# A change to a kernel

A Trainium2 kernel in raw Bass for eight cores. Each change is traced through the code before it is run; then its result is given, and at the end why.

## The inputs

From the reference program:

~~~python
kernel_name = 'mk_seq_postln_d1_jaxref_1024_683f3a'
def setup_inputs(seed: int = 0):
    np.random.seed(seed)
    _w = jnp.asarray
    def _L0_attn_setup():
        import jax, jax.numpy as jnp
        import numpy as np
        DIM = 1024
        NUM_HEADS = 16
        NUM_KV_HEADS = 2
        HEAD_DIM = DIM // NUM_HEADS
        REPEATS = NUM_HEADS // NUM_KV_HEADS
        WINDOW = 256
        HALF = WINDOW // 2
        BATCH, SEQ = (2, 2048)
        key = jax.random.key(seed)
        ks = jax.random.split(key, 9)
        sc = 1.0 / np.sqrt(DIM)
        return {'x': jax.random.normal(ks[0], (BATCH, SEQ, DIM), jnp.float32), 'Wq': jax.random.normal(ks[1], (DIM, NUM_HEADS * HEAD_DIM), jnp.float32) * sc, 'bq': jax.random.normal(ks[2], (NUM_HEADS * HEAD_DIM,), jnp.float32) * 0.01, 'Wk': jax.random.normal(ks[3], (DIM, NUM_KV_HEADS * HEAD_DIM), jnp.float32) * sc, 'bk': jax.random.normal(ks[4], (NUM_KV_HEADS * HEAD_DIM,), jnp.float32) * 0.01, 'Wv': jax.random.normal(ks[5], (DIM, NUM_KV_HEADS * HEAD_DIM), jnp.float32) * sc, 'bv': jax.random.normal(ks[6], (NUM_KV_HEADS * HEAD_DIM,), jnp.float32) * 0.01, 'Wo': jax.random.normal(ks[7], (DIM, DIM), jnp.float32) * sc, 'bo': jax.random.normal(ks[8], (DIM,), jnp.float32) * 0.01}
    _L0_attn_in = _L0_attn_setup()
    def _L0_ffn_setup():
        import jax, jax.numpy as jnp
        import numpy as np
        DIM = 1024
        def _reference_tuple_inner(x, W_r, W_k, W_v, mu_r, mu_k):
            B, T, C = x.shape
            x_prev = jnp.concatenate([jnp.zeros((B, 1, C), x.dtype), x[:, :-1, :]], axis=1)
            xr = mu_r * x + (1.0 - mu_r) * x_prev
            xk = mu_k * x + (1.0 - mu_k) * x_prev
            r = jax.nn.sigmoid(jnp.einsum('btc,dc->btd', xr, W_r))
            k = jnp.einsum('btc,dc->btd', xk, W_k)
            k_act = jnp.square(jax.nn.relu(k))
            out = r * jnp.einsum('btc,dc->btd', k_act, W_v)
            new_state = x[:, -1, :]
            return (out, new_state)
        key = jax.random.key(seed)
        ks = jax.random.split(key, 6)
        B, T, C = (8, 2048, DIM)
        x = jax.random.normal(ks[0], (B, T, C), dtype=jnp.float32)
        s = 1.0 / np.sqrt(C)
        W_r = jax.random.uniform(ks[1], (C, C), jnp.float32, -s, s)
        W_k = jax.random.uniform(ks[2], (C, C), jnp.float32, -s, s)
        W_v = jax.random.uniform(ks[3], (C, C), jnp.float32, -s, s)
        mu_r = jax.random.uniform(ks[4], (C,), jnp.float32)
        mu_k = jax.random.uniform(ks[5], (C,), jnp.float32)
        return {'x': x, 'W_r': W_r, 'W_k': W_k, 'W_v': W_v, 'mu_r': mu_r, 'mu_k': mu_k}
    _L0_ffn_in = _L0_ffn_setup()
    _d = {
        "L0_attn_x": _L0_attn_in["x"],
        "L0_attn_Wq": _L0_attn_in["Wq"],
        "L0_attn_bq": _L0_attn_in["bq"],
        "L0_attn_Wk": _L0_attn_in["Wk"],
        "L0_attn_bk": _L0_attn_in["bk"],
        "L0_attn_Wv": _L0_attn_in["Wv"],
        "L0_attn_bv": _L0_attn_in["bv"],
        "L0_attn_Wo": _L0_attn_in["Wo"],
        "L0_attn_bo": _L0_attn_in["bo"],
        "L0_ffn_W_r": _L0_ffn_in["W_r"],
        "L0_ffn_W_k": _L0_ffn_in["W_k"],
        "L0_ffn_W_v": _L0_ffn_in["W_v"],
        "L0_ffn_mu_r": _L0_ffn_in["mu_r"],
        "L0_ffn_mu_k": _L0_ffn_in["mu_k"],
    }
    _x0 = _d["L0_attn_x"]
    _d["L0_attn_x"] = jax.random.normal(jax.random.fold_in(jax.random.key(seed), 1), (4, 4096, 1024), dtype=_x0.dtype)
    del _x0
    return _d
~~~

## The kernel

This version passes the check below. Lines that stand in the diff are not repeated here, as marked.

~~~python
import numpy as np
import concourse.bass as bass
import concourse.mybir as mybir
from concourse.bass_utils import run_bass_kernel_spmd
from contextlib import ExitStack
F32 = mybir.dt.float32
BF16 = mybir.dt.bfloat16
AF = mybir.ActivationFunctionType
ALU = mybir.AluOpType
D = 1024
KC = 8
B_ = 4
# ... lines 13 to 29 stand in the diff
        slot_units[n].append(len(units))
        units.append(u)
# ... lines 32 to 50 stand in the diff
            put(n, ("k", h, u[1]) if u[0] == "k" else (u[0], 2 * h + u[1], u[2]))
    return units, slot_units
UNITS, SLOT = plan_units()
INDEX = {u: k for k, u in enumerate(UNITS)}
BY_ACT = "KVqkr"
ACT_COUNT, DVE_COUNT = [], []
for _u in UNITS:
    ACT_COUNT.append((ACT_COUNT[-1] if ACT_COUNT else 0) + (_u[0] in BY_ACT))
    DVE_COUNT.append((DVE_COUNT[-1] if DVE_COUNT else 0) + (_u[0] not in BY_ACT))
def build_nc():
    nc = bass.Bass("TRN2", target_bir_lowering=False)
    st = ExitStack()
    def dram(name, shape, kind="ExternalInput"):
        return nc.dram_tensor(name, shape, F32, kind=kind)
    def sb(name, shape, dt=BF16):
        return st.enter_context(nc.sbuf_tensor(name, shape, dt))
    def sem(name):
        return st.enter_context(nc.semaphore(name))
    xt_in = [dram("xt%d" % g, [4, 128, 2, XW[g]]) for g in range(5)]
    xres = dram("xres", [NT * 128, D])
    wq_in = dram("wq", [4, 128, KC, 256])
    wk_in = dram("wk", [128, KC, 128])
    wv_in = dram("wv", [128, KC, 128])
    wo_in = dram("wo", [KC, 128, D])
    wr_in = dram("wr", [KC, 128, D])
    wkf_in = dram("wkf", [KC, 128, D])
# ... lines 77 to 83 stand in the diff
    bufq = sb("bufq", [128, KC, D])
    w16k = sb("w16k", [128, KC, 128])
    w16v = sb("w16v", [128, KC, 128])
    w16o = sb("w16o", [128, KC, D])
    w16r = sb("w16r", [128, KC, D])
    w16kf = sb("w16kf", [128, KC, D])
# ... lines 90 to 115 stand in the diff
    psc = st.enter_context(nc.psum_tensor("psc", [128, 4, 512], F32))
# ... lines 117 to 122 stand in the diff
    th = [bufq[:, 4 + 2 * h:6 + 2 * h, :].bitcast(F32).rearrange("p a b -> p (a b)") for h in range(2)]
    bq_s, bk_s, bv_s = cols[:, 0:8], cols[:, 8:9], cols[:, 9:10]
    m_lo, m_hi = cols[:, 10:11], cols[:, 11:12]
    mur_s, muk_s = cols[:, 12:20], cols[:, 20:28]
    d_cols, d_mask, d_ident, d_bo = sem("d_cols"), sem("d_mask"), sem("d_ident"), sem("d_bo")
    d_wk, d_wv, d_wo = sem("d_wk"), sem("d_wv"), sem("d_wo")
    d_wr, d_wkf, d_wvf = sem("d_wr"), sem("d_wkf"), sem("d_wvf")
    d_wq = [sem("d_wq%d" % j) for j in range(4)]
# ... lines 131 to 164 stand in the diff
            bank = u % 3
            if u >= 3:
                if UNITS[u - 3][0] in BY_ACT:
                    e.wait_ge(s_ea, ACT_COUNT[u - 3])
                else:
                    e.wait_ge(s_ed, DVE_COUNT[u - 3])
            if kind in "KV":
                w, w_sem = (w16k, d_wk) if kind == "K" else (w16v, d_wv)
                if kind == "K":
                    e.wait_ge(d_xt[a], 64)
                if a == 0:
                    e.wait_ge(w_sem, 16)
                for kc in range(KC):
                    mm = e.matmul(pm[:, bank, 0:XW[a]], w[:, kc, :], xt[:, a % 2, kc, 0:XW[a]],
                                  start=(kc == 0), stop=(kc == KC - 1))
            elif kind == "q":
                if a == 0 and b % 2 == 0:
                    e.wait_ge(d_wq[b // 2], 16)
                for kc in range(KC):
                    mm = e.matmul(pm[:, bank, 0:QHI[a] - QLO[a]],
                                  bufq[:, kc, 128 * b:128 * b + 128],
                                  xt[:, a % 2, kc, QLO[a]:QHI[a]],
# ... lines 187 to 201 stand in the diff
                    e.wait_ge(s_mix, 8 * a + 8)
                if a == 0 and b == 0:
                    e.wait_ge(d_wkf, 128)
                for j in range(2):
                    dc = 2 * b + j
                    for kc in range(KC):
                        mm = e.matmul(pm[:, bank, 256 * j:256 * j + 256],
                                      w16kf[:, kc, 128 * dc:128 * dc + 128],
                                      xk[a % 2][:, kc, :],
                                      start=(kc == 0), stop=(kc == KC - 1))
            elif kind == "r":
                if a == 0 and b == 0:
                    e.wait_ge(d_wr, 128)
                for kc in range(KC):
                    mm = e.matmul(pm[:, bank, :],
                                  xr[(a // 2) % 2][:, kc, 128 * (a % 2):128 * (a % 2) + 128],
                                  w16r[:, kc, 512 * b:512 * b + 512],
                                  start=(kc == 0), stop=(kc == KC - 1))
            else:
                if a % 2 == 0 and b == 0:
                    e.wait_ge(s_ka, 4 * (a // 2) + 4)
                if a == 0 and b == 0:
                    e.wait_ge(d_wvf, 128)
                for kc in range(KC):
                    mm = e.matmul(pm[:, bank, :],
                                  kact[(a // 2) % 2][:, kc, 128 * (a % 2):128 * (a % 2) + 128],
# ... lines 228 to 248 stand in the diff
        e.wait_ge(d_mask, 16)
# ... lines 250 to 278 stand in the diff
            if kind not in BY_ACT:
                return
            src = pm[:, u % 3, :]
            e.wait_ge(s_mm, u + 1)
# ... lines 283 to 354 stand in the diff
                             bias=st1[:, tau % 2, 9:10]).then_inc(s_y, 1)
            for t in range(2):
                h, f = divmod(n - F0 - 10 - 2 * t, 12)
                if f == 0 and 0 <= h < NH:
                    r = 2 * h + t
# ... lines 360 to 366 stand in the diff
                if f == 0 and 0 <= h < NH:
                    r = 2 * h + t
                    e.wait_ge(s_ln2, r + 1)
                    e.activation(zb[:, r % 2, :], zb[:, r % 2, :], AF.Identity,
# ... lines 371 to 398 stand in the diff
                return
            src = pm[:, u % 3, :]
            e.wait_ge(s_mm, u + 1)
            if kind == "o":
                z = zx[:, a % 2, 512 * b:512 * b + 512]
                if b == 0:
                    e.wait_ge(d_xres[a % 2], 16 * (a // 2 + 1))
                    if a >= 2:
                        e.wait_ge(s_ln1, a - 1)
                e.scalar_tensor_tensor(z, src, 1.0, z, ALU.mult, ALU.add,
                                       accum_out=st1[:, a % 2, b:b + 1]).then_inc(s_ed, 1)
            else:
                e.wait_ge(s_ea, ACT_COUNT[INDEX[("r", a, b)]])
                if a >= 2 and b == 0:
                    e.wait_ge(d_out[a % 2], 16 * (a // 2))
                e.scalar_tensor_tensor(zb[:, a % 2, 512 * b:512 * b + 512],
                                       th[a % 2][:, 512 * b:512 * b + 512], 1.0, src,
                                       ALU.add, ALU.mult).then_inc(s_ed, 1)
                if b == 1:
                    if a >= 2:
                        e.wait_ge(s_ln2, a - 1)
                    e.wait_ge(s_ed, DVE_COUNT[u])
                    e.scalar_tensor_tensor(zb[:, a % 2, :], zb[:, a % 2, :], 0.5,
                                           qy[:, a + 1, :, :].rearrange("p a b -> p (a b)"),
                                           ALU.mult, ALU.add,
                                           accum_out=st2[:, a % 2, 0:1]).then_inc(s_z2, 1)
        def shift_diff(h):
            par = h % 2
            e.wait_ge(d_yT[par], 16 * (2 * (h // 2) + 2 + par))
            if h == 0:
                e.wait_ge(d_yT[1], 16)
                e.wait_ge(s_mm, INDEX[("q", 4, 7)] + 1)
            e.tensor_copy(yT[:, par, :, 15:16], yT[:, 1 - par, :, 271:272]).then_inc(s_pc, 1)
            if h >= 2:
                e.wait_ge(s_mm, INDEX[("r", 2 * (h - 2) + 1, 1)] + 1)
            e.wait_ge(s_pc, h + 1)
            e.tensor_tensor(xr[par][:, :, :], yT[:, par, :, 16:272], yT[:, par, :, 15:271],
                            ALU.subtract).then_inc(s_d, 1)
        def mix(h, c):
            par = h % 2
            if c == 0:
                e.wait_ge(s_d, h + 1)
            e.scalar_tensor_tensor(xk[par][:, c, :], xr[par][:, c, :], muk_s[:, c:c + 1],
# ... lines 442 to 460 stand in the diff
            if 0 <= h < NH and c < 8:
                if c == 0:
                    shift_diff(h)
                mix(h, c)
    def gpsimd(e):
        def x_piece(g, j):
            e.dma_start(xt[:, g % 2, 2 * j:2 * j + 2, 0:XW[g]], xt_in[g].ap()[j]).then_inc(d_xt[g], 16)
        def wq_piece(j):
            e.dma_start(bufq[:, :, 256 * j:256 * j + 256], wq_in.ap()[j]).then_inc(d_wq[j], 16)
        e.dma_start(w16k[:, :, :], wk_in.ap()).then_inc(d_wk, 16)
        for j in range(4):
            x_piece(0, j)
        wq_piece(0)
        e.dma_start(mask[:, :, :], mask_in.ap()).then_inc(d_mask, 16)
        e.dma_start(ident[:, :], ident_in.ap()).then_inc(d_ident, 16)
        e.wait_ge(d_xt[0], 64)
        wq_piece(1)
        e.wait_ge(d_wq[0], 16)
        e.dma_start(w16v[:, :, :], wv_in.ap()).then_inc(d_wv, 16)
        wq_piece(2)
        e.wait_ge(d_wq[1], 16)
        wq_piece(3)
        e.wait_ge(d_wq[2], 16)
        e.dma_start(bo16[:, :], bo_in.ap()).then_inc(d_bo, 16)
        def small(ins, s=s_p):
            nonlocal n_p
            n_p += 1
            ins.then_inc(s, 1)
            e.wait_ge(s_p, n_p)
        n_p = 0
        def layer_norm(stat, two, masked, done):
            total = stat[:, 0:1]
            if two:
                small(e.tensor_tensor(stat[:, 3:4], stat[:, 0:1], stat[:, 1:2], ALU.add))
                total = stat[:, 3:4]
            small(e.tensor_scalar(stat[:, 4:5], total, -1.0 / D, 0.0, ALU.mult, ALU.add))
            small(e.tensor_tensor(stat[:, 5:6], stat[:, 4:5], stat[:, 4:5], ALU.mult))
            small(e.tensor_scalar(stat[:, 6:7], stat[:, 2:3], 1.0 / D, 1e-5, ALU.mult, ALU.add))
            small(e.tensor_tensor(stat[:, 7:8], stat[:, 6:7], stat[:, 5:6], ALU.subtract))
            if masked:
                small(e.tensor_tensor(stat[:, 10:11], stat[:, 7:8], mhalf[:, :], ALU.pow))
                small(e.tensor_tensor(stat[:, 8:9], stat[:, 10:11], m_lo, ALU.mult))
            else:
                small(e.tensor_tensor(stat[:, 8:9], stat[:, 7:8], mhalf[:, :], ALU.pow))
# ... lines 505 to 519 stand in the diff
            if n < 4:
                x_piece(1, n)
            if 4 <= n < 12:
                e.dma_start(w16o[:, n - 4, :], wo_in.ap()[n - 4]).then_inc(d_wo, 16)
            if 12 <= n < 14:
                e.dma_start(zx[:, n - 12, :], xres.ap()[128 * (n - 12):128 * (n - 12) + 128, :]) \
                    .then_inc(d_xres[n - 12], 16)
            if 0 <= piece < 4:
                if piece == 0:
                    e.wait_ge(s_mm, INDEX[("q", 0, 7)] + 1)
                x_piece(2, piece)
            if 4 <= piece < 8:
                if piece == 4:
                    e.wait_ge(s_mm, INDEX[("q", 1, 7)] + 1)
                x_piece(3, piece - 4)
            if 8 <= piece < 16:
                e.dma_start(w16kf[:, piece - 8, :], wkf_in.ap()[piece - 8]).then_inc(d_wkf, 16)
            if 16 <= piece < 20:
                if piece == 16:
                    e.wait_ge(s_mm, INDEX[("q", 2, 7)] + 1)
                x_piece(4, piece - 16)
            if 20 <= piece < 28:
                e.dma_start(w16r[:, piece - 20, :], wr_in.ap()[piece - 20]).then_inc(d_wr, 16)
            if 28 <= piece < 36:
                e.dma_start(w16vf[:, piece - 28, :], wvf_in.ap()[piece - 28]).then_inc(d_wvf, 16)
            for t in range(2):
                h, f = divmod(n - F0 - 11 - 2 * t, 12)
                if f == 0 and 0 <= h < NH:
                    r = 2 * h + t
                    e.wait_ge(s_sq2, r + 1)
                    layer_norm(st2[:, r % 2, :], False, False, s_ln2)
    def sync(e):
# ... lines 552 to 569 stand in the diff
                e.wait_ge(d_yT[par], 16 * before)
# ... lines 571 to 581 stand in the diff
            h, f = divmod(n - F0 + 12, 12)
            if 0 <= h < NH and f in (0, 2):
                par = h % 2
                if h == 0 and f == 0:
                    y_transpose(0, 1, 128, 0)
                if f == 0 and h >= 1:
                    e.wait_ge(s_pc, h)
                y_transpose(2 * h + 1 + f // 2, par, 64 * f, 2 * (h // 2) + par + f // 2)
            for t in range(2):
                h, f = divmod(n - F0 - 13 - 2 * t, 12)
                if f == 0 and 0 <= h < NH:
                    r = 2 * h + t
                    e.wait_ge(s_o, r + 1)
                    if r >= 2:
                        e.wait_ge(d_out[r % 2], 16 * (r // 2))
                    e.dma_start(out.ap()[128 * r:128 * r + 128, :], zb[:, r % 2, :]) \
                        .then_inc(d_out[r % 2], 16)
        e.wait_ge(d_out[0], 16 * NH)
        e.wait_ge(d_out[1], 16 * NH)
    with nc.Block() as block:
        @block.sync
        def _(e):
            sync(e)
        @block.gpsimd
        def _(e):
            gpsimd(e)
        @block.tensor
        def _(e):
            tensor(e)
        @block.scalar
        def _(e):
            scalar(e)
        @block.vector
        def _(e):
            vector(e)
    st.close()
    nc.finalize()
    return nc
_NC_CACHE = None
def _get_nc():
    global _NC_CACHE
    if _NC_CACHE is None:
        _NC_CACHE = build_nc()
    return _NC_CACHE
def _by_chunks(w):
    return np.ascontiguousarray(w.reshape(KC, 128, w.shape[1]))
def _rows_first(w):
    n = w.shape[1]
    return np.ascontiguousarray(w.reshape(KC, 128, n).transpose(1, 0, 2))
def _host_inputs(L0_attn_x, L0_attn_Wq, L0_attn_bq, L0_attn_Wk, L0_attn_bk,
                 L0_attn_Wv, L0_attn_bv, L0_attn_Wo, L0_attn_bo,
                 L0_ffn_W_r, L0_ffn_W_k, L0_ffn_W_v, L0_ffn_mu_r, L0_ffn_mu_k):
    x = np.ascontiguousarray(np.asarray(L0_attn_x, dtype=np.float32))
# ... lines 635 to 642 stand in the diff
        wk=_rows_first(np.asarray(L0_attn_Wk, np.float32)),
        wv=_rows_first(np.asarray(L0_attn_Wv, np.float32)),
        wo=_by_chunks(np.asarray(L0_attn_Wo, np.float32)[order, :]),
        wr=_by_chunks(np.asarray(L0_ffn_W_r, np.float32).T),
        wkf=_by_chunks(np.asarray(L0_ffn_W_k, np.float32).T),
# ... lines 648 to 661 stand in the diff
        xT = np.ascontiguousarray(xp.T).reshape(KC, 128, XC).transpose(1, 0, 2)
        cols = np.zeros((128, 32), dtype=np.float32)
        cols[:, 0:8] = bq
        cols[:, 8] = np.asarray(L0_attn_bk, np.float32)
        cols[:, 9] = np.asarray(L0_attn_bv, np.float32)
        cols[:, 10] = 0.0 if h == 0 else 1.0
        cols[:, 11] = 1.0 if h == 0 else 0.0
        cols[:, 12:20] = np.asarray(L0_ffn_mu_r, np.float32).reshape(8, 128).T
        cols[:, 20:28] = np.asarray(L0_ffn_mu_k, np.float32).reshape(8, 128).T
        m = dict(shared)
# ... lines 672 to 678 stand in the diff
def kernel(**inputs):
    in_maps = _host_inputs(**inputs)
    nc = _get_nc()
    res = run_bass_kernel_spmd(nc, in_maps, core_ids=list(range(8)))
    full = np.empty((B_, S, D), dtype=np.float32)
    for core in range(8):
        b, h = divmod(core, 2)
        full[b, h * T:(h + 1) * T, :] = np.asarray(res.results[core]["out"])
    return full
~~~

## The check

Each version is built for the chip and then run in the instruction-level simulator with its race detector on. The run must end, and the outputs must be finite and agree with the reference within bounds. A version can fail by a data race, a semaphore race, a deadlock, NaN or inf, wrong values, a read of memory that it has not written, or a refusal by the build. The simulator fills memory that was never written with NaN and refuses most reads of bytes that still belong to an earlier tile.

## Change 1, to the kernel above

~~~diff
--- before.py
+++ after.py
@@ -13,17 +13,18 @@
 S = 4096
 T = 2048
 NT = 17
+NB = 33
 NKEY = 19
-XC = NKEY * 128
-NP = 8 * NT
+XC = 192 + T + 128
+NP = 4 * NB
 NH = 8
 F0 = 72
 NSLOT = F0 + 12 * NH + 6
 BIG = 1.0e30
-XW = (512, 512, 512, 512, 384)
+XW = (512, 512, 512, 512, 320)
 QLO = (128, 0, 0, 0, 0)
-QHI = (512, 512, 512, 512, 256)
-GSLOT = (None, 6, 22, 36, 50)
+QHI = (512, 512, 512, 512, 192)
+GSLOT = (None, 7, 22, 36, 50)
 def plan_units():
     units, slot_units = [], {n: [] for n in range(-1, NSLOT)}
     def put(n, u):
@@ -32,19 +33,19 @@
     put(-1, ("K", 0, 0))
     put(-1, ("q", 0, 0))
     put(-1, ("q", 0, 1))
-    todo = {n: [("q", 0, n + 2)] for n in range(6)}
-    todo[1].append(("V", 0, 0))
+    todo = {n: [("q", 0, 2 * n + 2), ("q", 0, 2 * n + 3)] for n in range(3)}
+    todo[3] = [("V", 0, 0)]
     for g in range(1, 5):
-        free = [n for n in range(GSLOT[g], NSLOT) if n < 14 or n % 8 not in (6, 7)]
+        free = [n for n in range(GSLOT[g], NSLOT) if n < 11 or n % 8 not in (3, 4)]
         us = [("K", g, 0), ("V", g, 0)] + [("q", g, dc) for dc in range(8)]
         todo.update({n: [u] for n, u in zip(free, us)})
     ffn = [("k", j) for j in range(4)] + [(a, t, nh) for a in "rv" for t in range(2) for nh in range(2)]
     for n in range(NSLOT):
-        s, i = divmod(n, 8)
         for u in todo.get(n, ()):
             put(n, u)
-        if 1 <= s <= NT and i in (6, 7):
-            put(n, ("o", s - 1, i - 6))
+        tau, i = divmod(n - 11, 8)
+        if 0 <= tau < NT and i in (0, 1):
+            put(n, ("o", tau, i))
         if 0 <= n - F0 < 12 * NH:
             h, f = divmod(n - F0, 12)
             u = ffn[f]
@@ -77,7 +78,7 @@
     wvf_in = dram("wvf", [KC, 128, D])
     cols_in = dram("cols", [128, 32])
     bo_in = dram("bo", [1, D])
-    mask_in = dram("mask", [128, 2, 128])
+    mask_in = dram("mask", [128, 2, 64])
     ident_in = dram("ident", [128, 128])
     out = dram("out", [T, D], "ExternalOutput")
     bufx = sb("bufx", [128, 2, KC, 512])
@@ -90,26 +91,24 @@
     w16vf = sb("w16vf", [128, KC, D])
     qy = sb("qy", [128, NT, 8, 128])
     k16 = sb("k16", [128, XC])
-    vt = sb("vt", [128, 512])
-    v16 = sb("v16", [128, NKEY, 128])
-    p16 = sb("p16", [128, 16, 384])
-    pt = sb("pt", [128, 8, 2, 3, 128])
+    vt = sb("vt", [128, 64 + XC + 64])
+    v16 = sb("v16", [128, 2, NKEY, 128])
+    p16 = sb("p16", [128, 2, 2, 2, 2, 320])
+    pt = sb("pt", [128, 2, 2, 2, 5, 128])
     ao = sb("ao", [128, 2, 8, 128])
     zx = sb("zx", [128, 2, D], F32)
     yT = sb("yT", [128, 2, KC, 272])
-    krelu = sb("krelu", [128, 2, 512])
     zb = sb("zb", [128, 2, D], F32)
-    junk1 = sb("junk1", [128, D])
-    junk2 = sb("junk2", [128, D])
-    mask = sb("mask_s", [128, 2, 128])
+    junk = sb("junk", [128, D])
+    mask = sb("mask_s", [128, 2, 64])
     ident = sb("ident_s", [128, 128])
     bo16 = sb("bo16", [1, D])
-    ones1 = sb("ones1", [1, 128])
+    ones = sb("ones", [1, 128])
     cols = sb("cols_s", [128, 32], F32)
     bkm = sb("bkm", [128, 4], F32)
     nmax = sb("nmax", [128, 4, 2], F32)
-    sall = sb("sall", [128, 2, 16], F32)
-    rall = sb("rall", [128, 2, 16], F32)
+    sall = sb("sall", [128, 2, 8], F32)
+    rall = sb("rall", [128, 2, 8], F32)
     st1 = sb("st1", [128, 2, 12], F32)
     st2 = sb("st2", [128, 2, 12], F32)
     mhalf = sb("mhalf", [128, 1], F32)
@@ -117,6 +116,8 @@
     po = st.enter_context(nc.psum_tensor("po", [128, 512], F32))
     pm = st.enter_context(nc.psum_tensor("pm", [128, 3, 512], F32))
     xt = bufx
+    krelu = vt[:, 0:1024].rearrange("p (a b) -> p a b", b=512)
+    qb = qy[:, :, :, :].rearrange("p t a b -> p (t a b)").rearrange("p (s a b) -> p s a b", a=8, b=64)
     xr = [bufx[:, h, 0:4, :].rearrange("p a (b c) -> p (a b) c", c=256) for h in range(2)]
     xk = [bufx[:, h, 4:8, :].rearrange("p a (b c) -> p (a b) c", c=256) for h in range(2)]
     kact = [bufq[:, 2 * h:2 * h + 2, :].rearrange("p a (b c) -> p (a b) c", c=256) for h in range(2)]
@@ -131,34 +132,38 @@
     d_xt = [sem("d_xt%d" % g) for g in range(5)]
     d_xres = [sem("d_xres%d" % j) for j in range(2)]
     d_out = [sem("d_out%d" % j) for j in range(2)]
-    d_pt = [sem("d_pt%d" % j) for j in range(4)]
+    d_pt = [[sem("d_pt%d%d" % (r, j)) for j in range(2)] for r in range(2)]
     d_vt = sem("d_vt")
     d_yT = [sem("d_yT%d" % j) for j in range(2)]
-    s_qk, s_mm, s_av = sem("s_qk"), sem("s_mm"), sem("s_av")
+    s_qk, s_mm, s_av, s_lo = sem("s_qk"), sem("s_mm"), sem("s_av"), sem("s_lo")
     s_cst, s_mx, s_rc, s_nm = sem("s_cst"), sem("s_mx"), sem("s_rc"), sem("s_nm")
     s_ed, s_z2, s_pc, s_d, s_mix = sem("s_ed"), sem("s_z2"), sem("s_pc"), sem("s_d"), sem("s_mix")
+    s_ka = sem("s_ka")
     s_ex, s_ea, s_ao, s_sq1 = sem("s_ex"), sem("s_ea"), sem("s_ao"), sem("s_sq1")
-    s_y, s_ka, s_sq2, s_o = sem("s_y"), sem("s_ka"), sem("s_sq2"), sem("s_o")
+    s_y, s_sq2, s_o = sem("s_y"), sem("s_sq2"), sem("s_o")
     s_p, s_ln1, s_ln2 = sem("s_p"), sem("s_ln1"), sem("s_ln2")
-    def key_group(tau):
-        return min((tau + 2) // 4, 4)
+    def key_group(b):
+        return min((64 * b + 319) // 512, 4)
+    def value_group(b):
+        return min((b // 2 + 2 + b % 2) // 4, 4)
     def tensor(e):
         def qk(n):
-            tau, i = divmod(n, 8)
-            if i == 0:
-                e.wait_ge(s_ea, ACT_COUNT[INDEX[("K", key_group(tau), 0)]])
-            if tau in (0, 3, 7, 11, 15):
-                e.wait_ge(s_ea, ACT_COUNT[INDEX[("q", (tau + 1) // 4, i)]])
+            b, j = divmod(n, 4)
+            if j == 0:
+                e.wait_ge(s_ea, ACT_COUNT[INDEX[("K", key_group(b), 0)]])
+            if b % 8 == 6 or b == 0:
+                e.wait_ge(s_ea, ACT_COUNT[INDEX[("q", (b + 2) // 8, 2 * j + 1)]])
             if n >= 2:
                 e.wait_ge(s_ex, n - 1)
             for g in range(2):
-                mm = e.matmul(psc[:, 2 * (n % 2) + g, 0:384],
-                              qy[64 * g:64 * g + 64, tau, i, :],
-                              k16[64 * g:64 * g + 64, 128 * tau:128 * tau + 384],
-                              start=True, stop=False)
+                e.matmul(psc[:, 2 * (n % 2) + g, 0:320],
+                         qb[64 * g:64 * g + 64, b + 1, 2 * j:2 * j + 2, :],
+                         k16[64 * g:64 * g + 64, 64 * b:64 * b + 320],
+                         start=True, stop=False)
             for g in range(2):
-                edges = psc[:, 2 * (n % 2) + g, 0:384].rearrange("p (c w) -> p c w", w=128)[:, 0:3:2, :]
-                mm = e.matmul(edges, ident[:, :], mask[:, :, :], start=False, stop=True)
+                edges = psc[:, 2 * (n % 2) + g, 0:320].rearrange("p (c w) -> p c w", w=64)[:, 0:5:4, :]
+                mm = e.matmul(edges, ident[64 * g:64 * g + 64, :], mask[64 * g:64 * g + 64, :, :],
+                              start=False, stop=True)
             mm.then_inc(s_qk, 1)
         def unit(u):
             kind, a, b = UNITS[u]
@@ -187,15 +192,16 @@
                                   start=(kc == 0), stop=(kc == KC - 1))
             elif kind == "o":
                 if b == 0:
-                    e.wait_ge(s_ao, 2 * a + 2)
+                    e.wait_ge(s_ao, 2 * a + 1)
+                if a == 0 and b == 0:
+                    e.wait_ge(s_cst, 1)
                 if a == 0 and b == 0:
                     e.wait_ge(d_wo, 128)
                     e.wait_ge(d_bo, 16)
-                    e.wait_ge(s_cst, 1)
                 for kc in range(KC):
                     e.matmul(pm[:, bank, :], ao[:, a % 2, kc, :], w16o[:, kc, 512 * b:512 * b + 512],
                              start=(kc == 0), stop=False)
-                mm = e.matmul(pm[:, bank, :], ones1[:, :], bo16[:, 512 * b:512 * b + 512],
+                mm = e.matmul(pm[:, bank, :], ones[:, :], bo16[:, 512 * b:512 * b + 512],
                               start=False, stop=True)
             elif kind == "k":
                 if b == 0:
@@ -228,21 +234,27 @@
                                   w16vf[:, kc, 512 * b:512 * b + 512],
                                   start=(kc == 0), stop=(kc == KC - 1))
             mm.then_inc(s_mm, 1)
-        def av(tau, half):
-            e.wait_ge(d_pt[2 * half], 16 * (tau + 1))
-            e.wait_ge(d_pt[2 * half + 1], 16 * (tau + 1))
-            if half == 0:
-                g_last = min((tau + 2) // 4, 4)
-                e.wait_ge(d_vt, 16 * (g_last + 1))
-            if 2 * tau + half >= 1:
-                e.wait_ge(s_ao, 2 * tau + half)
-            for c in range(3):
-                for g in range(2):
-                    mm = e.matmul(po[64 * g:64 * g + 64, :],
-                                  v16[:, tau + c, 64 * g:64 * g + 64],
-                                  pt[:, 4 * half:4 * half + 4, g, c, :],
-                                  start=(c == 0), stop=(c == 2),
-                                  tile_position=(0, 64 * g), skip_group_check=True)
+        def av(b):
+            r, k = b % 2, b // 2
+            e.wait_ge(d_pt[r][0], 16 * (k + 1))
+            e.wait_ge(d_pt[r][1], 16 * (k + 1))
+            e.wait_ge(d_vt, 32 * (value_group(b) + 1))
+            if b >= 1:
+                e.wait_ge(s_ao, b)
+            even = [(0, 64, 2, k + r + 2), (0, 128, 0, k + r), (0, 128, 1, k + r + 1)]
+            odd = [(0, 128, 3, k + 1), (0, 128, 4, k + 2), (64, 128, 2, k)]
+            for kind, parts in enumerate((even, odd)):
+                for m, (lo, hi, c, vc) in enumerate(parts):
+                    if lo == 64:
+                        e.wait_ge(s_lo, b + 1)
+                    for g in range(2):
+                        mm = e.matmul(po[64 * g:64 * g + 64, 256 * kind:256 * kind + 256],
+                                      v16[lo:hi, (b + kind) % 2, vc, 64 * g:64 * g + 64],
+                                      pt[lo:hi, r, :, g, c, :],
+                                      start=(m == 0), stop=(m == 2),
+                                      tile_position=(lo, 64 * g), skip_group_check=True)
+                    if hi == 64:
+                        mm.then_inc(s_lo, 1)
             mm.then_inc(s_av, 1)
         for u in SLOT[-1]:
             unit(u)
@@ -250,29 +262,29 @@
         e.wait_ge(d_ident, 16)
         qk(0)
         for n in range(NSLOT):
-            s, i = divmod(n, 8)
+            if n < 3:
+                for u in SLOT[n]:
+                    unit(u)
             if n + 1 < NP:
                 qk(n + 1)
-            for u in SLOT[n]:
-                unit(u)
-            if 1 <= s <= NT and i == 0:
-                av(s - 1, 0)
-            if 1 <= s <= NT and i == 4:
-                av(s - 1, 1)
+            if n >= 3:
+                for u in SLOT[n]:
+                    unit(u)
+            b, i = divmod(n - 8, 4)
+            if 0 <= b < NB and i == 0:
+                av(b)
     def scalar(e):
         e.add_instruction(mybir.InstLoadActFuncSet(
             name=nc.get_next_instruction_name(), act_func_set_id=0, ins=[], outs=[]))
-        def exp_pair(n):
-            tau, i = divmod(n, 8)
+        def exp_step(n):
+            b, j = divmod(n, 4)
             e.wait_ge(s_mx, n + 1)
-            if tau >= 1 and i % 2 == 0:
-                e.wait_ge(d_pt[i // 2], 16 * tau)
-            if tau >= 2 and i in (0, 4):
-                e.wait_ge(s_rc, 2 * (tau - 2) + i // 4 + 1)
+            if b >= 2 and j % 2 == 0:
+                e.wait_ge(d_pt[b % 2][j // 2], 16 * (b // 2))
             for g in range(2):
-                a = e.activation(p16[:, 2 * i + g, :], psc[:, 2 * (n % 2) + g, 0:384], AF.Exp,
+                a = e.activation(p16[:, b % 2, j // 2, g, j % 2, :], psc[:, 2 * (n % 2) + g, 0:320], AF.Exp,
                                  bias=nmax[:, n % 4, g:g + 1],
-                                 accum_out=sall[:, tau % 2, 2 * i + g:2 * i + g + 1])
+                                 accum_out=sall[:, b % 2, 2 * j + g:2 * j + g + 1])
             a.then_inc(s_ex, 1)
         def evac(u):
             kind, a, b = UNITS[u]
@@ -283,72 +295,77 @@
             if kind in "KV":
                 if a == 0 and kind == "K":
                     e.wait_ge(s_cst, 1)
-                if a >= 1 and kind == "V":
-                    e.wait_ge(d_vt, 16 * a)
-                dst = k16[:, 512 * a:512 * a + XW[a]] if kind == "K" else vt[:, 0:XW[a]]
+                if kind == "K":
+                    dst = k16[:, 512 * a:512 * a + XW[a]]
+                else:
+                    dst = vt[:, 64 + 512 * a:64 + 512 * a + XW[a]]
                 bias = bk_s if kind == "K" else bv_s
                 edge = bkm[:, 0:2] if kind == "K" else bkm[:, 2:4]
                 if a == 0:
-                    e.activation(dst[:, 0:256], src[:, 0:256], AF.Identity, bias=edge[:, 0:1])
-                    e.activation(dst[:, 256:512], src[:, 256:512], AF.Identity,
+                    e.activation(dst[:, 0:192], src[:, 0:192], AF.Identity, bias=edge[:, 0:1])
+                    e.activation(dst[:, 192:512], src[:, 192:512], AF.Identity,
                                  bias=bias).then_inc(s_ea, 1)
                 elif a == 4:
-                    e.activation(dst[:, 0:256], src[:, 0:256], AF.Identity, bias=bias)
-                    e.activation(dst[:, 256:384], src[:, 256:384], AF.Identity,
+                    e.activation(dst[:, 0:192], src[:, 0:192], AF.Identity, bias=bias)
+                    e.activation(dst[:, 192:320], src[:, 192:320], AF.Identity,
                                  bias=edge[:, 1:2]).then_inc(s_ea, 1)
                 else:
                     e.activation(dst, src, AF.Identity, bias=bias).then_inc(s_ea, 1)
             elif kind == "q":
                 w = QHI[a] - QLO[a]
-                t0 = (512 * a + QLO[a]) // 128 - 1
-                e.activation(qy[:, t0:t0 + w // 128, b, :],
-                             src[:, 0:w].rearrange("p (t c) -> p t c", c=128),
+                b0 = (512 * a + QLO[a] - 128) // 64
+                e.activation(qb[:, b0 + 1:b0 + 1 + w // 64, b, :],
+                             src[:, 0:w].rearrange("p (t c) -> p t c", c=64),
                              AF.Identity, bias=bq_s[:, b:b + 1]).then_inc(s_ea, 1)
             elif kind == "k":
-                e.activation(krelu[:, (4 * a + b) % 2, :], src, AF.Relu).then_inc(s_ea, 1)
+                if a == 0 and b == 0:
+                    e.wait_ge(d_vt, 32 * 5)
+                if 4 * a + b >= 2:
+                    e.wait_ge(s_ka, 4 * a + b - 1)
+                e.activation(krelu[:, b % 2, :], src, AF.Relu).then_inc(s_ea, 1)
             else:
                 if a >= 2 and b == 0:
                     e.wait_ge(s_ed, DVE_COUNT[INDEX[("v", a - 2, 1)]])
                 e.activation(th[a % 2][:, 512 * b:512 * b + 512], src, AF.Tanh,
                              scale=0.5).then_inc(s_ea, 1)
-        def square(h, j):
-            e.wait_ge(s_ea, ACT_COUNT[INDEX[("k", h, j)]])
-            if h >= 2 and j == 0:
-                e.wait_ge(s_mm, INDEX[("v", 2 * (h - 2) + 1, 1)] + 1)
-            e.activation(kact[h % 2][:, 2 * j:2 * j + 2, :],
-                         krelu[:, (4 * h + j) % 2, :].rearrange("p (a b) -> p a b", b=256),
-                         AF.Square).then_inc(s_ka, 1)
-        def ao_out(tau, half):
-            e.wait_ge(s_av, 2 * tau + half + 1)
+        def ao_out(b):
+            tau, half = divmod(b + 1, 2)
+            e.wait_ge(s_av, b + 1)
             if tau >= 2 and half == 0:
                 e.wait_ge(s_mm, INDEX[("o", tau - 2, 1)] + 1)
-            e.activation(ao[:, tau % 2, 4 * half:4 * half + 4, :],
-                         po[:, :].rearrange("p (a b) -> p a b", b=128),
-                         AF.Copy).then_inc(s_ao, 1)
+            heads = ao[:, tau % 2, :, 64 * half:64 * half + 64] \
+                .rearrange("p (s k a) q -> p k s a q", k=2, a=2)
+            for kind in range(2):
+                a = e.activation(heads[:, kind, :, :, :],
+                                 po[:, 256 * kind:256 * kind + 256].rearrange("p (s a q) -> p s a q", a=2, q=64),
+                                 AF.Copy)
+            a.then_inc(s_ao, 1)
+        def sq1_before(n):
+            return max(0, min(NT, (n - 15) // 8 + 1))
+        def sq2_before(n):
+            return sum(1 for h in range(NH) for t in range(2) if F0 + 10 + 2 * t + 12 * h < n)
         for u in SLOT[-1]:
             evac(u)
         for n in range(NSLOT):
-            s, i = divmod(n, 8)
-            if 1 <= s <= NT and i == 1:
-                ao_out(s - 1, 0)
-            if 1 <= s <= NT and i == 5:
-                ao_out(s - 1, 1)
-            for u in SLOT[n - 1]:
-                if UNITS[u][0] == "k":
-                    square(UNITS[u][1], UNITS[u][2])
+            b, i = divmod(n - 9, 4)
+            if 0 <= b < NB and i == 0:
+                ao_out(b)
             if n < NP:
-                exp_pair(n)
+                exp_step(n)
             for u in SLOT[n]:
                 evac(u)
-            if 2 <= s < NT + 2 and i == 0:
-                tau = s - 2
+            tau, i = divmod(n - 14, 8)
+            if 0 <= tau < NT and i == 0:
                 e.wait_ge(s_ed, DVE_COUNT[INDEX[("o", tau, 1)]])
                 if tau >= 1:
-                    e.wait_ge(s_ln1, tau)
-                e.activation(junk1[:, :], zx[:, tau % 2, :], AF.Square,
+                    e.wait_ge(s_sq1, tau)
+                if sq2_before(n) >= 1:
+                    e.wait_ge(s_sq2, sq2_before(n))
+                if tau >= 2:
+                    e.wait_ge(s_ln1, tau - 1)
+                e.activation(junk[:, :], zx[:, tau % 2, :], AF.Square,
                              accum_out=st1[:, tau % 2, 2:3]).then_inc(s_sq1, 1)
-            if 2 <= s < NT + 2 and i == 2:
-                tau = s - 2
+            if 0 <= tau < NT and i == 2:
                 e.wait_ge(s_ln1, tau + 1)
                 e.activation(qy[:, tau, :, :].rearrange("p a b -> p (a b)"), zx[:, tau % 2, :],
                              AF.Identity, scale=st1[:, tau % 2, 8:9],
@@ -360,7 +377,9 @@
                     e.wait_ge(s_z2, r + 1)
                     if r >= 1:
                         e.wait_ge(s_ln2, r)
-                    e.activation(junk2[:, :], zb[:, r % 2, :], AF.Square,
+                    if sq1_before(n + 1) >= 1:
+                        e.wait_ge(s_sq1, sq1_before(n + 1))
+                    e.activation(junk[:, :], zb[:, r % 2, :], AF.Square,
                                  accum_out=st2[:, r % 2, 2:3]).then_inc(s_sq2, 1)
             for t in range(2):
                 h, f = divmod(n - F0 - 12 - 2 * t, 12)
@@ -371,28 +390,40 @@
                                  scale=st2[:, r % 2, 8:9],
                                  bias=st2[:, r % 2, 9:10]).then_inc(s_o, 1)
     def vector(e):
-        e.memset(ones1[:, :], 1.0)
+        e.memset(ones[:, :], 1.0)
+        e.memset(vt[:, 0:64], 0.0)
+        e.memset(vt[:, 64 + XC:128 + XC], 0.0)
+        e.memset(ao[:, 0, :, 0:64], 0.0)
         e.memset(mhalf[:, :], -0.5)
         e.wait_ge(d_cols, 16)
         e.tensor_tensor(bkm[:, 0:1], bk_s, m_lo, ALU.mult)
         e.tensor_tensor(bkm[:, 1:2], bk_s, m_hi, ALU.mult)
         e.tensor_tensor(bkm[:, 2:3], bv_s, m_lo, ALU.mult)
         e.tensor_tensor(bkm[:, 3:4], bv_s, m_hi, ALU.mult).then_inc(s_cst, 1)
-        def max_pair(n):
+        def max_step(n):
             e.wait_ge(s_qk, n + 1)
-            e.tensor_reduce(nmax[:, n % 4, :], psc[:, 2 * (n % 2):2 * (n % 2) + 2, 0:384],
+            e.tensor_reduce(nmax[:, n % 4, :], psc[:, 2 * (n % 2):2 * (n % 2) + 2, 0:320],
                             mybir.AxisListType.X, ALU.max, negate=True).then_inc(s_mx, 1)
-        def recip(tau, half):
-            e.wait_ge(s_ex, 8 * tau + 4 * half + 4)
-            e.reciprocal(rall[:, tau % 2, 8 * half:8 * half + 8],
-                         sall[:, tau % 2, 8 * half:8 * half + 8]).then_inc(s_rc, 1)
-        def norm(tau, quarter):
-            if quarter % 2 == 0:
-                e.wait_ge(s_rc, 2 * tau + quarter // 2 + 1)
-            for hh in range(4 * quarter, 4 * quarter + 4):
-                t = e.tensor_scalar(p16[:, hh, :], p16[:, hh, :], rall[:, tau % 2, hh:hh + 1],
-                                    None, ALU.mult)
+        def normalise(b, pair):
+            e.wait_ge(s_ex, 4 * b + 2 * pair + 2)
+            e.reciprocal(rall[:, b % 2, 4 * pair:4 * pair + 4],
+                         sall[:, b % 2, 4 * pair:4 * pair + 4]).then_inc(s_rc, 1)
+            e.wait_ge(s_rc, 2 * b + pair + 1)
+            for j in range(2):
+                for g in range(2):
+                    part = p16[:, b % 2, pair, g, j, :]
+                    r = 4 * pair + 2 * j + g
+                    t = e.tensor_scalar(part, part, rall[:, b % 2, r:r + 1], None, ALU.mult)
             t.then_inc(s_nm, 1)
+        def square(u):
+            kind, a, b = UNITS[u]
+            if kind != "k":
+                return
+            e.wait_ge(s_ea, ACT_COUNT[u])
+            if a >= 2 and b == 0:
+                e.wait_ge(s_mm, INDEX[("v", 2 * (a - 2) + 1, 1)] + 1)
+            half = krelu[:, b % 2, :].rearrange("p (a b) -> p a b", b=256)
+            e.tensor_tensor(kact[a % 2][:, 2 * b:2 * b + 2, :], half, half, ALU.mult).then_inc(s_ka, 1)
         def evac(u):
             kind, a, b = UNITS[u]
             if kind in BY_ACT:
@@ -442,19 +473,15 @@
                                    yT[:, par, c, 15:271], ALU.mult, ALU.add)
             e.scalar_tensor_tensor(xr[par][:, c, :], xr[par][:, c, :], mur_s[:, c:c + 1],
                                    yT[:, par, c, 15:271], ALU.mult, ALU.add).then_inc(s_mix, 1)
-        max_pair(0)
+        max_step(0)
         for n in range(NSLOT):
-            s, i = divmod(n, 8)
-            if 1 <= s <= NT and i == 0:
-                recip(s - 1, 1)
-            if s < NT and i == 4:
-                recip(s, 0)
             if n + 1 < NP:
-                max_pair(n + 1)
-            if 1 <= s <= NT and i in (0, 1):
-                norm(s - 1, 2 + i)
-            if s < NT and i in (4, 5):
-                norm(s, i - 4)
+                max_step(n + 1)
+            b, i = divmod(n - 2, 4)
+            if 0 <= b < NB and i in (0, 2):
+                normalise(b, i // 2)
+            for u in SLOT[n - 1]:
+                square(u)
             for u in SLOT[n]:
                 evac(u)
             h, c = divmod(n - F0 + 8, 12)
@@ -505,15 +532,14 @@
             e.tensor_tensor(stat[:, 9:10], stat[:, 4:5], stat[:, 8:9], ALU.mult).then_inc(done, 1)
         e.wait_ge(s_cst, 1)
         for n in range(NSLOT):
-            s, i = divmod(n, 8)
-            if 0 <= s - 2 < NT and i == 1:
-                tau = s - 2
+            tau, i = divmod(n - 15, 8)
+            if 0 <= tau < NT and i == 0:
                 e.wait_ge(s_sq1, tau + 1)
                 layer_norm(st1[:, tau % 2, :], True, tau == 0, s_ln1)
-            if 2 <= s < NT and i == 3:
-                e.wait_ge(s_y, s - 1)
-                e.dma_start(zx[:, s % 2, :], xres.ap()[128 * s:128 * s + 128, :]) \
-                    .then_inc(d_xres[s % 2], 16)
+            if 0 <= tau < NT - 2 and i == 2:
+                e.wait_ge(s_y, tau + 1)
+                e.dma_start(zx[:, tau % 2, :], xres.ap()[128 * (tau + 2):128 * (tau + 3), :]) \
+                    .then_inc(d_xres[tau % 2], 16)
             piece = 2 * ((n - 14) // 3) + (n - 14) % 3 if n >= 14 and (n - 14) % 3 < 2 else -1
             if 1 <= n < 14 or 0 <= piece < 36:
                 e.wait_ge(s_ex, n)
@@ -552,18 +578,24 @@
         e.dma_start(cols[:, :], cols_in.ap()).then_inc(d_cols, 16)
         def v_transpose(g):
             e.wait_ge(s_ea, ACT_COUNT[INDEX[("V", g, 0)]])
-            if g >= 1:
-                e.wait_ge(d_vt, 16 * g)
-            e.dma_start(v16[:, 4 * g:4 * g + XW[g] // 128, :], vt[:, 0:XW[g]],
-                        transpose=True).then_inc(d_vt, 16)
-        def p_transpose(tau, quarter):
-            e.wait_ge(s_nm, 4 * tau + quarter + 1)
-            if tau >= 1:
-                e.wait_ge(s_av, 2 * (tau - 1) + quarter // 2 + 1)
-                e.wait_ge(d_pt[quarter], 16 * tau)
-            e.dma_start(pt[:, 2 * quarter:2 * quarter + 2, :, :, :].rearrange("p a g c q -> p (a g c) q"),
-                        p16[:, 4 * quarter:4 * quarter + 4, :].rearrange("p a (c b) -> p (a c) b", b=128),
-                        transpose=True).then_inc(d_pt[quarter], 16)
+            if g == 0:
+                e.wait_ge(s_cst, 1)
+            else:
+                e.wait_ge(d_vt, 32 * g)
+            chunks = -(-XW[g] // 128)
+            for copy in range(2):
+                e.dma_start(v16[:, copy, 4 * g:4 * g + chunks, :],
+                            vt[:, 512 * g + 64 - 64 * copy:512 * g + 64 - 64 * copy + 128 * chunks],
+                            transpose=True).then_inc(d_vt, 16)
+        def p_transpose(b, pair):
+            r = b % 2
+            e.wait_ge(s_nm, 2 * b + pair + 1)
+            if b >= 2:
+                e.wait_ge(s_av, b - 1)
+                e.wait_ge(d_pt[r][pair], 16 * (b // 2))
+            e.dma_start(pt[:, r, pair, :, :, :].rearrange("p g c q -> p (g c) q"),
+                        p16[:, r, pair, :, :, :].rearrange("p g s w -> p (g s w)"),
+                        transpose=True).then_inc(d_pt[r][pair], 16)
         def y_transpose(tau, par, col, before):
             e.wait_ge(s_y, tau + 1)
             if before >= 1:
@@ -571,11 +603,9 @@
             e.dma_start(yT[:, par, :, 16 + col:144 + col], qy[:, tau, :, :],
                         transpose=True).then_inc(d_yT[par], 16)
         for n in range(NSLOT):
-            s, i = divmod(n, 8)
-            if 1 <= s <= NT and i in (0, 1):
-                p_transpose(s - 1, 2 + i)
-            if s < NT and i in (4, 5):
-                p_transpose(s, i - 4)
+            b, j = divmod(n - 2, 4)
+            if 0 <= b < NB and j in (0, 2):
+                p_transpose(b, j // 2)
             for u in SLOT[n - 1]:
                 if UNITS[u][0] == "V" and n >= 1:
                     v_transpose(UNITS[u][1])
@@ -635,8 +665,8 @@
     heads = np.array([h for i in range(8) for h in (i, 8 + i)])
     order = (heads[:, None] * 64 + np.arange(64)[None, :]).reshape(-1)
     wq = _rows_first(np.asarray(L0_attn_Wq, np.float32)[:, order])
-    r = np.arange(128)[:, None]
-    w = np.arange(128)[None, :]
+    r = np.arange(128)[:, None] % 64
+    w = np.arange(64)[None, :]
     mask = np.stack([np.where(w >= r, 0.0, -BIG), np.where(w < r, 0.0, -BIG)], 1).astype(np.float32)
     shared = dict(
         wq=np.ascontiguousarray(wq.reshape(128, KC, 4, 256).transpose(2, 0, 1, 3)),
@@ -648,14 +678,14 @@
         wvf=_by_chunks(np.asarray(L0_ffn_W_v, np.float32).T),
         bo=np.ascontiguousarray(np.asarray(L0_attn_bo, np.float32).reshape(1, D)),
         mask=mask,
-        ident=np.eye(128, dtype=np.float32),
+        ident=np.tile(np.eye(64, dtype=np.float32), (2, 2)),
     )
     bq = np.asarray(L0_attn_bq, np.float32)[order].reshape(8, 128).T
     in_maps = []
     for core in range(8):
         b, h = divmod(core, 2)
         t0 = h * T
-        lo = t0 - 256
+        lo = t0 - 192
         xp = np.zeros((XC, D), dtype=np.float32)
         s_lo, s_hi = max(lo, 0), min(lo + XC, S)
         xp[s_lo - lo:s_hi - lo, :] = x[b, s_lo:s_hi, :]
@@ -672,7 +702,7 @@
         for g in range(5):
             xg = xT[:, :, 512 * g:512 * g + XW[g]].reshape(128, 4, 2, XW[g])
             m["xt%d" % g] = np.ascontiguousarray(xg.transpose(1, 0, 2, 3))
-        m["xres"] = np.ascontiguousarray(xp[128:128 + NT * 128, :])
+        m["xres"] = np.ascontiguousarray(xp[64:64 + NT * 128, :])
         m["cols"] = cols
         in_maps.append(m)
     return in_maps
~~~

### Trace

1. Hunks in order.
- Constants: NB=33, XC=2368, NP=132, XW[4]=320, QHI[4]=192, GSLOT[1]=7.
- `plan_units`: q(0,2..7) in slots 0–2, V0 in slot 3, "o" units at 11+8τ and 12+8τ.
- `mask_in` becomes [128,2,64].
- SBUF: `vt` 2496 wide, `v16` two copies, `p16` and `pt` reshaped, one `junk`, `ones`, `sall`/`rall` 8 wide.
- Views: `krelu` in `vt[:, 0:1024]`, `qb` over `qy`.
- Semaphores: `d_pt` 2×2, new `s_lo`; `key_group`, `value_group`.
- `qk`: 64-query blocks, 3-D stationary, mask matmul on 64 rows.
- "o" wait `s_ao ≥ 2a+1`.
- `av(b)`: six parts into `po`, with `s_lo`.
- Tensor loop order.
- `exp_step`, `evac`, `ao_out`, `junk` waits; the `s_rc` wait and the V wait on `d_vt` go.
- Vector: memsets, `normalise`, `square`.
- Gpsimd: layer norm slots.
- Sync: two V transposes, new `p_transpose`.
- Host: mask, ident, `lo`, `xres`.

2. Space. `vt` grows 3968 B, `v16` 4864 B; `p16` shrinks 2048 B, `pt` 2048 B (12288 to 10240), `krelu` 2048 B, junk 2048 B. Net about +0.5 KB; the total cannot be formed from the printed lines.

3. Deadlock in the first slots? Tensor order: K0, q0, q1, qk(0), [q2, q3, qk(1)], [q4, q5, qk(2)], [q6, q7, qk(3)]. qk(1) needs evac of q(0,3), which scalar slot 0 runs after `exp_step(0)`; that needs only `max_step(0)` and qk(0). qk(2) needs `s_ex ≥ 1` and q(0,5), evacuated in scalar slot 1. q6 (u=7) needs evac of u=4, scalar slot 0. No cycle here.

4. Later groups. Group 1 takes slots 7, 8, 9, 10, 13–18 (11 and 12 are skipped). qk for b=4, n=16, is issued in slot 15 and `key_group(4)` = 575//512 = 1, K1 in slot 7. b=6, j=0 (slot 23) needs q(1,1), slot 10. av(0) in slot 8: `value_group(0)`=0, `d_vt ≥ 32`. av(3) in slot 20: (1+2+1)//4 = 1, V1 in slot 8. Group 4 starts at 50: K4 at 50, V4 at 53, q(4,7) at 63. av(32) needs `d_vt ≥ 160`, five pairs of 16. All are met in time.

5. q layout. Group 0: w=384, b0=0, `qb` blocks 1–6. Group 1: b0=6, blocks 7–14. Group 4: b0=30, blocks 31–33; `qb` has 34. qk reads block b+1; b=6 is the first to read block 7 and waits on group (6+2)//8=1. b=30 waits on group 4. The wait on dc=2j+1 also covers 2j, being a later count of `s_ea`.

6. y(τ) overwrites `qy[:, τ]` = blocks 2τ, 2τ+1, read by qk for b=2τ−1, 2τ, steps up to 8τ+3. The write is in scalar slot 16+8τ, after `exp_step` of those steps, which waited through `s_mx` and `s_qk`. Ordered.

7. Token alignment. `xp` column 192 is t0. Block b holds columns 128+64b, keys 64b..64b+319. `ao_out(b)` puts b=0 at τ=0, half 1, so tile τ starts at column 64+128τ, matching `xp[64:...]`. Tile 0 half 0 is the memset, ordered by `s_cst`. Output tile 1 starts at column 192. The "o" wait 2a+1 covers b ≤ 2a. Edge biases: columns below 192, and 2048+192=2240=t0+T. Consistent.

8. Mask. Stationary columns are (head s, query), 128 wide. `ident[64g:64g+64, :]` is [I64 | I64], so output row m receives mask row m%64. Chunk 0 keeps w ≥ r, chunk 4 keeps w < r: 256 keys per query, the same form as the old 384-wide window. The edges AP has 2×64 columns inside bank 2(n%2)+g.

9. P transpose and AV. Per g, `p16` holds 640 = (s0 320, s1 320), five chunks: c0, c1 = s0 keys 0–255; c2 = s0 256–319 on partitions 0–63 and s1 0–63 on 64–127; c3, c4 = s1 64–319. Copy 0 chunk i covers keys 128i; copy 1 covers 128i−64. b=0 even: copy 0 chunks 2 (low half), 0, 1. b=0 odd: copy 1 chunks 1, 2 (keys 64–319) and chunk 0 high half (keys 0–63). b=1 even: copy 1 chunks 1, 2, 3 = keys 64, 192, 320. b=1 odd: copy 0 chunks 1, 2 and chunk 0 high = keys 64–127. b=32: chunk 18 at most. The last V transpose reads `vt` to 2112+384=2496, padded by the second memset. Indices agree.

10. PSUM bits in `po`. The odd group's `start=True` clears the bank bits only after the even group's last matmul in program order. The first even part writes all 256 columns on 64 partitions, so the later parts add. No group is broken.

11. Row tiles in one bank. The Trainium skill, PSUM page, warns that different row tiles must not write one bank at once. The `hi == 64` part increments `s_lo` on its g=1 matmul, and the `lo == 64` part waits `s_lo ≥ b+1`. One increment per b, so the values match. In `qk`, row tile g always writes its own bank. The 128-row parts next to 64-row parts in `po` have no wait; the case that the page gives as measured names only row tiles of one tiling mode, so this stays a residual risk.

12. Removed `s_rc` wait before writing `sall[:, b%2]`. `exp_step` waits `d_pt[b%2][pair] ≥ 16(b//2)`; that transpose waited on `s_nm`, which follows the reciprocal via `s_rc`. The chain covers `sall` and `p16`. `rall` reuse: `normalise` waits on `s_ex`, which follows the same chain. `p_transpose` waits `s_av ≥ b−1` before overwriting `pt[:, r]`.

13. Removed V wait. V groups now write disjoint `vt` ranges. Copy 1 for g reads the last 64 columns of group g−1, covered by a higher `s_ea` count. `krelu` first written after `d_vt ≥ 160`; reuse waits `s_ka ≥ 4a+b−1`. Vector `square` runs one slot later, while evac needs it two slots later.

14. sq1(τ) at slot 14+8τ waits `s_sq1 ≥ τ` and `s_sq2 ≥ sq2_before(n)`, which counts 82+2t+12h < n exactly. sq2 at slot n waits `s_sq1 ≥ sq1_before(n+1)` = (n−14)//8+1, capped at NT = 17, the count with slot ≤ n. At n=94: sq1(10) waits `s_sq2 ≥ 2`, then sq2(r=2) waits `s_sq1 ≥ 11`. sq2 after sq2 is chained by `s_ln2 ≥ r`. Every wait points backwards on the queue.

15. Weaker `s_ln1 ≥ τ−1` still covers the same parity of `st1`. Gpsimd reloads `zx` at 17+8τ after `s_y`; o(τ+2) evac at 27+8τ waits for it. `ao_out(b)` waits `s_av`; av(b) waits `s_ao ≥ b`, given in scalar slot 5+4b.

16. Semaphore ambiguity. `d_vt` is only waited at multiples of 32, and pair g issues after `d_vt ≥ 32g`. Each `d_pt` has one DMA in flight. The wait line of the "k" unit and part of `sync` are left out.

17. No fault was found. The riskiest new access is the `lo == 64` matmul into `po`, closed by `e.wait_ge(s_lo, b + 1)`. Residual risks are the 3-D stationary operand and mixed tile sizes in `po`. The version should pass.

Verdict before the run: it passes the check (chance of passing: 66 in 100).

### Result

The version passed the check. It also gave the right result on a Trainium2 chip.

## Why change 1 passed

A near version failed with a data race:

~~~text
PsumBankConflict: PSUM bank conflict (core 0): PE WRITE(po) and the earlier PE WRITE(po) both use PSUM bank 4, partitions 0-31, and nothing orders them: the earlier instruction is PE instruction #137 and engine PE is only synchronized with PE instructions through #112. PSUM collision: two Tensor Engine matmuls from different row tiles (stationary operands at SBUF partitions 0 and 64, tiling mode 64x64) write the same PSUM bank quadrant (partitions 0-63 and 0-63) without ordering. The PE array runs different row tiles of one tiling mode concurrently; on trn2 this is NRT error 1004 (PSUM_COLLISION) at 4 or more fp32 columns per matmul and silently wrong sums at 1-2 columns.
[cut]
~~~

From that version to this one:

~~~diff
--- before.py
+++ after.py
@@ -136,5 +136,5 @@
     d_vt = sem("d_vt")
     d_yT = [sem("d_yT%d" % j) for j in range(2)]
-    s_qk, s_mm, s_av = sem("s_qk"), sem("s_mm"), sem("s_av")
+    s_qk, s_mm, s_av, s_lo = sem("s_qk"), sem("s_mm"), sem("s_av"), sem("s_lo")
     s_cst, s_mx, s_rc, s_nm = sem("s_cst"), sem("s_mx"), sem("s_rc"), sem("s_nm")
     s_ed, s_z2, s_pc, s_d, s_mix = sem("s_ed"), sem("s_z2"), sem("s_pc"), sem("s_d"), sem("s_mix")
@@ -246,4 +246,6 @@
             for kind, parts in enumerate((even, odd)):
                 for m, (lo, hi, c, vc) in enumerate(parts):
+                    if lo == 64:
+                        e.wait_ge(s_lo, b + 1)
                     for g in range(2):
                         mm = e.matmul(po[64 * g:64 * g + 64, 256 * kind:256 * kind + 256],
@@ -252,4 +254,6 @@
                                       start=(m == 0), stop=(m == 2),
                                       tile_position=(lo, 64 * g), skip_group_check=True)
+                    if hi == 64:
+                        mm.then_inc(s_lo, 1)
             mm.then_inc(s_av, 1)
         for u in SLOT[-1]:
~~~

The tightest spot is in `av(b)`. The 64-key halves of chunk 2 are multiplied from two 64-row tiles: the even part `(0, 64, 2, k + r + 2)` at SBUF partition 0 and the odd part `(64, 128, 2, k)` at partition 64. Both write `po[64 * g:64 * g + 64, ...]`, one bank of 512 fp32, at columns 0–255 and 256–511.

The rule stands in the message and in the Trainium skill, page "PSUM — Partial Sum Buffer": different row tiles of one tiling mode run at once and must not write the same bank quadrant, and software must order them. The two agree. Program order and the eight 128-row matmuls between the parts (four for each `g`) did not count as ordering.

The near version lacked `s_lo`. The message names stationary operands at partitions 0 and 64, mode 64x64, output partitions 0–63, so likely the `g = 0` matmuls of those two parts. Here `mm.then_inc(s_lo, 1)` sits on the last `hi == 64` matmul, and `e.wait_ge(s_lo, b + 1)` holds the `lo == 64` part; one increment per `b` makes the value exact. The next block's row-0 part waits `s_ao ≥ b`, which follows `s_av`. In the earlier kernel `av` used only `tile_position=(0, 64 * g)` with 128 rows.

The trace in hindsight. Step 11 decided it: it named the `hi == 64` and `lo == 64` parts in `po` and the `s_lo` pair, the lines the near version lacked. Steps 2 and 16 each hold a false statement, though neither changes the verdict. The run settles both residual doubts of step 17: the build accepted the 3-D stationary operand `qb[..., 2 * j:2 * j + 2, :]`, and the unguarded 128-row parts beside the 64-row parts raised no conflict; the chip run gave the right result. Step 2 is wrong that the total cannot be formed: every `sb(...)` line stands in the listing or the diff, and the new declarations add up to 211,700 B per partition before any padding. Its net of about +0.5 KB is also off: its own figures give +640 B, and with `k16`, `mask`, `sall` and `rall` the net is +128 B. Step 16 is wrong that lines are left out: the wait of the "k" unit, `e.wait_ge(s_mix, 8 * a + 8)`, and all of `sync` are printed.

To carry over. When a change splits a matmul into 64-row parts of one tiling mode at different `tile_position` rows that write one PSUM bank quadrant, check that a wait on a semaphore incremented on the earlier part's last matmul or a later one, or on one that follows it through another engine (as `s_ao` follows `s_av`), or an explicit drain, stands before the later part, even with other matmuls in between, and that the next trip is ordered too.
